# A change to a kernel

A Trainium2 kernel in Tile for eight cores. Each change is traced through the code before it is run; then its result is given, and at the end why.

## The inputs

From the reference program:

~~~python
kernel_name = 'mk_adaln_d1_jaxref_r8_506a92'
~~~

The reference program's inputs, by name, type and shape, before any split over the cores:

~~~text
L0_attn_x: bfloat16 [4, 512, 128]
L0_attn_wq: bfloat16 [128, 1024]
L0_attn_wk: bfloat16 [128, 256]
L0_attn_wv: bfloat16 [128, 256]
L0_attn_wr: bfloat16 [128, 64]
L0_attn_wo: bfloat16 [1024, 128]
L0_ffn_w_router: bfloat16 [128, 8]
L0_ffn_w_up: bfloat16 [7, 128, 512]
L0_ffn_w_gate: bfloat16 [7, 128, 512]
L0_ffn_w_down: bfloat16 [7, 512, 128]
L0_ffn_ws_up: bfloat16 [128, 512]
L0_ffn_ws_gate: bfloat16 [128, 512]
L0_ffn_ws_down: bfloat16 [512, 128]
L0_c: bfloat16 [4, 128]
L0_wmod: bfloat16 [128, 768]
~~~

## The kernel

This version passes the check below. Parts that the changes do not touch are left out, as marked.

~~~python
import math
from contextlib import ExitStack
import numpy as np
import concourse.bass as bass
from concourse import mybir
from concourse.kernels import custom_comms
DT = mybir.dt
F32, F16, BF16, F32R = DT.float32, DT.float16, DT.bfloat16, DT.float32r
ACT = mybir.ActivationFunctionType
ALU = mybir.AluOpType
AX = mybir.AxisListType
MAGIC = 12582912.0
# ... lines 13 to 25 left out
def kernel(tc, ins, outs):
# ... lines 27 to 50 left out
    with ExitStack() as es:
        cst = es.enter_context(tc.sbuf_pool(name="cst", bufs=1))
        dram = es.enter_context(tc.tile_pool(name="dram", bufs=1, space=bass.MemoryType.DRAM))
        at = es.enter_context(ExitStack())
        psW = at.enter_context(tc.psum_pool(name="psW", bufs=1))
        psS = at.enter_context(tc.psum_pool(name="psS", bufs=3))
        psR = at.enter_context(tc.psum_pool(name="psR", bufs=1))
        psO = at.enter_context(tc.psum_pool(name="psO", bufs=2))
# ... lines 59 to 62 left out
        def ps(pool, tag, shape=(128, 512), dt=F32):
            return pool.tile(list(shape), dt, name=tag, tag=tag)
        xb = cst.tile([128, 4, 128], BF16, name="xb")
        nc.sync.dma_start(out=xb[:], in_=x_in[0].rearrange("(t p) e -> p t e", p=128))
        cc = cst.tile([128, 1], BF16, name="cc")
        nc.scalar.dma_start(out=cc[:], in_=ins["L0_c"][:, :].rearrange("o e -> e o"))
        wmod = cst.tile([128, 768], BF16, name="wmod")
        nc.scalar.dma_start(out=wmod[:], in_=ins["L0_wmod"][:, :])
        k32 = cst.tile([128, 224], F32, name="k32")
# ... lines 72 to 76 left out
        wqs = cst.tile([128, 512], BF16, name="wqs")
        nc.sync.dma_start(out=wqs[:], in_=ins["L0_attn_wq"][:, :])
        wks = cst.tile([128, 128], BF16, name="wks")
        nc.sync.dma_start(out=wks[:], in_=ins["L0_attn_wk"][:, :])
        wvs = cst.tile([128, 128], BF16, name="wvs")
        nc.sync.dma_start(out=wvs[:], in_=ins["L0_attn_wv"][:, :])
        wos = cst.tile([128, 8, 128], BF16, name="wos")
# ... lines 84 to 101 left out
        def load_wd():
            for e in range(8):
                src = ins["L0_ffn_w_down"][e] if e < 7 else ins["L0_ffn_ws_down"][:, :]
                nc.sync.dma_start(out=wd[:, e], in_=src.rearrange("(c p) e -> p c e", p=128))
        id32 = k32[:, 0:128]
        theta = k32[:, 128:129]
        kma = k32[:, 129:130]
        kmb = k32[:, 130:131]
        halfpi = k32[:, 131:132]
        epsc = k32[:, 132:133]
        magc = k32[:, 133:134]
        id16 = k16[:, 0:128]
        neg16 = k16[:, 384:512]
        throw = k32[:, 136:168]
        tri16 = k16[:, 128:256]
        one16 = k16[:, 256:384]
        modc = cst.tile([128, 6], F32, name="modc")
        opc = cst.tile([128, 6], F32, name="opc")
# ... lines 120 to 122 left out
        def layernorm(wk1, src, nt, tag):
            st = wk1.tile([128, nt, 6], F32, name=tag + "st")
            mv = wk1.tile([128, nt, 2], F32, name=tag + "mv")
            sd = wk1.tile([128, nt], F32, name=tag + "sd")
            rs = wk1.tile([128, nt], F32, name=tag + "rs")
            nm = wk1.tile([128, nt], F32, name=tag + "nm")
            xn = wk1.tile([128, nt, 128], F32, name=tag + "xn")
            for t in range(nt):
                nc.vector.bn_stats(out=st[:, t, :], in_=src[:, t, :])
            for t in range(nt):
                nc.vector.bn_aggr(out=mv[:, t, :], in_=st[:, t, :])
            nc.scalar.activation(out=sd[:], in_=mv[:, :, 1], func=ACT.Sqrt, bias=epsc)
            nc.vector.reciprocal(out=rs[:], in_=sd[:])
            nc.vector.scalar_tensor_tensor(
                out=nm[:], in0=mv[:, :, 0], scalar=-1.0, in1=rs[:], op0=ALU.mult, op1=ALU.mult
            )
            for t in range(nt):
                nc.vector.tensor_scalar(
                    out=xn[:, t, :], in0=src[:, t, :], scalar1=rs[:, t : t + 1],
                    scalar2=nm[:, t : t + 1], op0=ALU.mult, op1=ALU.add,
                )
            return xn
        def transpose_mod(wk1, pt, xn, nt, ica, isa, tag, wkh=None, eng_l=nc.vector):
            for t in range(nt):
                nc.tensor.transpose(pt[:, t * 128 : (t + 1) * 128], xn[:, t, :], id32)
            n = nt * 128
            h32 = wk1.tile([128, n], F32, name=tag + "h32")
            hh = (wkh or wk1).tile([128, n], F16, name=tag + "hh")
            hl = (wkh or wk1).tile([128, n], F16, name=tag + "hl")
            nc.vector.tensor_scalar(
                out=h32[:], in0=pt[:, 0:n], scalar1=opc[:, ica : ica + 1], scalar2=modc[:, isa : isa + 1],
                op0=ALU.mult, op1=ALU.add,
            )
            nc.scalar.copy(out=hh[:], in_=h32[:])
            eng_l.tensor_tensor(out=hl[:], in0=h32[:], in1=hh[:], op=ALU.subtract)
            return h32, hh, hl
        if True:
            wkA = at.enter_context(tc.sbuf_pool(name="wkA", bufs=1))
            rq = at.enter_context(tc.sbuf_pool(name="rq", bufs=1))
            pre = ExitStack()
            wk1 = pre.enter_context(tc.sbuf_pool(name="wk1", bufs=1))
            rp = wk1
            qktt = []
            for i in range(2):
# ... lines 167 to 327 stand in the diff
                nc.scalar.activation(out=C, in_=w, func=ACT.Abs)
                nc.scalar.activation(out=C, in_=C, func=ACT.Sin, scale=-TWO_PI, bias=halfpi)
            def rope_tiles():
                return rq.tile([128, 2, 2, 512], F32R, name="stg", bufs=1)
            def rope_proj(p, dst, c0, n):
                for lh in range(2):
                    for i, hx in enumerate((hh, hl)):
                        nc.tensor.matmul(
                            out=dst[:, lh, 0:n], lhsT=wqd[:, p, lh].rearrange("p a b f -> p (a b f)"),
                            rhs=hx[:, c0 : c0 + n], start=(i == 0), stop=(i == 1),
                        )
            def rope_q(p, stg, pq, c0, n):
                C, S = cs[:, p, 0, c0 : c0 + n], cs[:, p, 1, c0 : c0 + n]
                ta = rq.tile([128, 2, n], F32, name=f"ta{n}", bufs=1)
                tb = rq.tile([128, 2, n], F32, name=f"tb{n}", bufs=1)
                q = stg[:, 0, :, c0 : c0 + n]
                for lh in range(2):
                    nc.vector.tensor_tensor(out=tb[:, lh, :], in0=pq[:, 1 - lh, 0:n], in1=S, op=ALU.mult)
                if n == 512:
                    for lh in range(2):
                        nc.vector.tensor_tensor(out=ta[:, lh, :], in0=pq[:, lh, 0:n], in1=C, op=ALU.mult)
                else:
                    nc.vector.tensor_tensor(
                        out=ta[:], in0=pq[:, :, 0:n], in1=C.unsqueeze(1).to_broadcast([128, 2, n]), op=ALU.mult
                    )
                nc.vector.tensor_tensor(out=q[:, 0, :], in0=ta[:, 0, :], in1=tb[:, 0, :], op=ALU.subtract)
                nc.vector.tensor_tensor(out=q[:, 1, :], in0=ta[:, 1, :], in1=tb[:, 1, :], op=ALU.add)
            tk = [rq.tile([128, 512], F32, name=f"tk{i}", bufs=1) for i in range(4)]
            def kparts(p):
                kv = p // 2
                return kk[:, kv, 0, :], kk[:, kv, 1, :], cs[:, p, 0, :], cs[:, p, 1, :]
            def rope_k_pool(p, stg, i):
                klo, khi, C, S = kparts(p)
                if i == 0:
                    nc.gpsimd.tensor_tensor(out=tk[0][:], in0=khi, in1=S, op=ALU.mult)
                elif i == 1:
                    nc.gpsimd.tensor_tensor(out=tk[1][:], in0=klo, in1=S, op=ALU.mult)
                elif i == 2:
                    nc.gpsimd.tensor_tensor(out=tk[2][:], in0=khi, in1=C, op=ALU.mult)
                else:
                    nc.gpsimd.tensor_tensor(out=stg[:, 1, 1, :], in0=tk[1][:], in1=tk[2][:], op=ALU.add)
            def rope_k_dve(p, stg):
                klo, khi, C, S = kparts(p)
                nc.vector.tensor_tensor(out=tk[3][:], in0=klo, in1=C, op=ALU.mult)
                nc.vector.tensor_tensor(out=stg[:, 1, 0, :], in0=tk[3][:], in1=tk[0][:], op=ALU.subtract)
            def rope_mask(p, eng=nc.sync, dst=None):
                eng.dma_start(
                    out=qktt[p % 2 if dst is None else dst][64:69].bitcast(F32),
                    in_=mk_d[20 * p : 20 * p + 20].rearrange("(r c) a n -> c a r n", c=5),
                )
            def rope_dma(p, stg, rs, eng=nc.sync, dst=None):
                qkt = qktt[p % 2 if dst is None else dst]
                for r in rs:
                    for lh in range(2):
                        eng.dma_start(
# ... lines 383 to 467 stand in the diff
            for ci, ch in enumerate(CHUNKS):
                o = QB[ci]
                for t_, jb in ch:
                    base[t_, jb] = o
                    o += 512 - 128 * jb
            PVORDER = [(0, 0), (0, 1), (0, 3), (1, 0), (1, 1), (1, 3), (0, 2), (1, 2)]
            Ps, Ys = {}, {}
            acc = wkA.tile([128, 4, 128], F32, name="acc")
            def view(P, o0, step, cnt):
                v = P[:].rearrange("p (a b) -> p a b", b=128)
                i0, k = o0 // 128, step // 128
                return v[:, i0 : i0 + k * (cnt - 1) + 1 : k, :]
# ... lines 480 to 485 left out
            def qk(u, ci):
                p, r = divmod(u, 4)
                s = r % 2
                if ci == 0:
                    Ps[u] = rp.tile([128, 2560], F32R, name="P", bufs=3)
                P = Ps[u]
                qt = qktt[p % 2]
                sp = ps(psS, "sc")
# ... lines 494 to 508 left out
            def pvm(u, lo, hi):
                p, r = divmod(u, 4)
                s, kv = r % 2, p // 2
                if lo == 0:
                    pos_[u] = ps(psO, "po")
                po, P = pos_[u], Ps[u]
# ... lines 515 to 522 left out
            def evac(u):
                p, r = divmod(u, 4)
                h, s = 2 * p + r // 2, r % 2
                po = pos_.pop(u)
# ... lines 527 to 537 left out
            def wo_mm(u, ts):
                p, r = divmod(u, 4)
                h, s = 2 * p + r // 2, r % 2
                if u not in pw_:
                    pw_[u] = psW.tile([128, 2, 512], F32, name="pw", tag="pw")
                kd = 65 if s == 0 else 128
                for t in ts:
                    nc.tensor.matmul(
                        out=pw_[u][:, t // 2, (t % 2) * 130 : (t % 2) * 130 + 130],
                        lhsT=Ys[u][0:kd, t * 128 : (t + 1) * 128], rhs=wor[s][0:kd, h, :], start=True, stop=True,
                    )
            def combine(u):
                p, r = divmod(u, 4)
                h, s = 2 * p + r // 2, r % 2
                pw = pw_.pop(u)
                Ys.pop(u)
                cf = rp.tile([128, 2, 2], F32, name="cf", bufs=2)
                den = pw[:, :, 0:260].rearrange("p a (b c) -> p a b c", c=130)[:, :, :, 128]
                nc.vector.reciprocal(out=cf[:], in_=den)
                nc.vector.tensor_tensor(
                    out=cf[:], in0=cf[:], in1=ww[:, h, s, :].rearrange("p (a b) -> p a b", b=2), op=ALU.mult
                )
                for t in range(4):
                    src = pw[:, t // 2, (t % 2) * 130 : (t % 2) * 130 + 128]
                    sc_ = cf[:, t // 2, t % 2 : t % 2 + 1]
                    if u == 0:
                        nc.vector.tensor_scalar(out=acc[:, t, :], in0=src, scalar1=sc_, scalar2=None, op0=ALU.mult)
                    else:
# ... lines 566 to 585 stand in the diff
                ngb = rp.tile([128, 128], BF16, name="ngb", bufs=1)
# ... lines 587 to 593 stand in the diff
                        pq = psR.tile([128, 2, 256], F32, name="pr", tag="pr")
                        rope_proj(p, pq, 256 * k, 256)
                        rope_q(p, st_, pq, 256 * k, 256)
                    rope_k_dve(p, st_)
                    rope_mask(p, nc.gpsimd, 1)
                    rope_dma(p, st_, range(4), nc.gpsimd, 1)
                    for r in range(4):
                        s_ = r % 2
                        for qt in range(4):
                            n = 128 * (qt + 1)
                            sx = psW.tile([128, 2, 512], F32, name="pw", tag="pw")
                            for t_ in range(2):
                                nc.tensor.matmul(
                                    out=sx[:, t_, 0:n], lhsT=qktt[1][:, 0, r, n - 128 : n],
                                    rhs=qktt[1][:, 1, r - s_ + t_, 0:n], start=True, stop=False, skip_group_check=True,
                                )
                                nc.tensor.matmul(
                                    out=sx[:, t_, n - 128 : n], lhsT=idb_[:], rhs=ngb[:], start=False, stop=True,
                                    skip_group_check=True,
                                )
                            nc.vector.tensor_reduce(
                                out=mx[:, 16 * qt + 4 * p + r : 16 * qt + 4 * p + r + 1], in_=sx[:, :, 0:n],
                                op=ALU.max, axis=AX.XY,
                            )
                nc.vector.tensor_scalar(out=mx[:], in0=mx[:], scalar1=-1.0, scalar2=None, op0=ALU.mult)
                pt = psR.tile([128, 2, 256], F32, name="pr", tag="pr")
                nc.tensor.matmul(out=pt[0:64, 0, 0:128], lhsT=mx[:], rhs=id32, start=True, stop=True)
                mt = rp.tile([64, 128], F32, name="mt", bufs=1)
                nc.vector.tensor_copy(out=mt[:], in_=pt[0:64, 0, 0:128])
                rows = mk_d[:].rearrange("(u c) a n -> u c a n", c=5)
                for qt in range(4):
                    nc.gpsimd.dma_start(
                        out=rows[:, 4, 0, 128 * qt : 128 * qt + 128], in_=mt[16 * qt : 16 * qt + 16, :]
                    )
            unsafe = nc.values_load(
                flag[0:1, 0:1],
# ... lines 630 to 646 stand in the diff
                    if live and k < 2:
                        pq = psR.tile([128, 2, 256], F32, name="pr", tag="pr")
                        rope_proj(np_, pq, 256 * k, 256)
                        if k == 0:
                            stg = rope_tiles()
                            rope_mask(np_)
                        rope_q(np_, stg, pq, 256 * k, 256)
                    if live and k == 2:
                        rope_k_dve(np_, stg)
                    for ci in range(5):
                        if u < 16:
# ... lines 658 to 666 left out
                    if live and k < 3:
                        rope_k_pool(np_, stg, k + 1)
                    if live and k == 2:
                        rope_dma(np_, stg, range(4))
                    if k == 3 and np_ < 3:
                        rope_k_pool(np_ + 1, None, 0)
                    if u == 6:
                        pg = ps(psR, "pr")
# ... lines 675 to 697 left out
                    if u == 10:
                        part = rq.tile([128, 8, 256], F32, name="part", tag="part")
# ... lines 700 to 704 left out
            with tc.collective(replica_groups=[list(range(8))], shared_outs=[recv[:]], sems=1) as cx:
                (rsem,) = cx.sems
                inc = cx.remote_dma_broadcast_einops(recv[:], part[:], remote_sem=rsem, rearrange="R p S f -> S p R f")
# ... lines 708 to 714 left out
        wk1 = es.enter_context(tc.sbuf_pool(name="wk2", bufs=1))
# ... lines 716 to 734 left out
        pr = ps(psF, "f")
# ... lines 736 to 758 left out
        def gate_up(srcs, tag):
            acts = []
            for c2 in range(2):
# ... lines 762 to 772 left out
                pa = wk1.tile([128, 512], BF16, name=f"pa{tag}{c2}")
# ... lines 774 to 776 left out
        with tc.manual_schedule(engines={mybir.EngineType.Activation}):
# ... lines 778 to 839 left out
~~~

## The check

Each version is built for the chip and then run in the instruction-level simulator with its race detector on. The run must end, and the outputs must be finite and agree with the reference within bounds. A version can fail by a data race, a semaphore race, a deadlock, NaN or inf, wrong values, a read of memory that it has not written, or a refusal by the build. The simulator fills memory that was never written with NaN and refuses most reads of bytes that still belong to an earlier tile. Tile gives a tile its slot at its first write; tiles of one tag take their slots in the order in which the code first writes them, while other ready work may be reordered; a deadlock over slots is found when the kernel is built.

## Change 1, to the kernel above

~~~diff
--- before.py
+++ after.py
@@ -167,161 +167,90 @@
                 qkt_ = wkA.tile([128, 2, 4, 512], F32R, name=f"qkt{i}")
                 nc.gpsimd.memset(qkt_[64:128].bitcast(F32), 0.0)
                 qktt.append(qkt_)
-            ec = wk1.tile([128, 1], F32, name="ec")
-            nc.scalar.activation(out=ec[:], in_=cc[:], func=ACT.Exp, scale=-1.0)
-            xn = layernorm(wk1, xb, 4, "l1")
-            nc.vector.tensor_scalar(out=ec[:], in0=ec[:], scalar1=1.0, scalar2=None, op0=ALU.add)
-            rc = wk1.tile([128, 1], F32, name="rc")
-            nc.vector.reciprocal(out=rc[:], in_=ec[:])
-            sc = wk1.tile([128, 1], F32, name="sc")
-            nc.vector.tensor_tensor(out=sc[:], in0=rc[:], in1=cc[:], op=ALU.mult)
-            sc2 = wkA.tile([128, 2], F16, name="sc2")
-            nc.vector.tensor_copy(out=sc2[:, 0:1], in_=sc[:])
-            nc.vector.tensor_tensor(out=sc2[:, 1:2], in0=sc[:], in1=sc2[:, 0:1], op=ALU.subtract)
-            pm = ps(psO, "po")
-            for j in range(6):
-                nc.tensor.matmul(
-                    out=pm[:, 2 * j : 2 * j + 2], lhsT=wmod[:, j * 128 : (j + 1) * 128], rhs=sc2[:],
-                    start=True, stop=True,
-                )
-            mod2 = wk1.tile([128, 6, 2], F32, name="mod2")
-            nc.vector.tensor_copy(out=mod2[:], in_=pm[:, 0:12].rearrange("p (a b) -> p a b", b=2))
-            nc.vector.tensor_tensor(out=modc[:], in0=mod2[:, :, 0], in1=mod2[:, :, 1], op=ALU.add)
-            nc.vector.tensor_scalar(out=opc[:], in0=modc[:], scalar1=1.0, scalar2=None, op0=ALU.add)
-            h32, hh, hl = transpose_mod(wk1, ps(psO, "po"), xn, 4, 1, 0, "a", wkA)
-            pl = ps(psR, "pr")
+            wor = [wkA.tile([128, 8, 130], F32R, name=f"wor{s}") for s in range(2)]
+            for s in range(2):
+                lo, dr = (64, 64) if s == 0 else (0, 0)
+                nc.vector.memset(wor[s][lo : lo + 64].bitcast(F32), 0.0)
+                nc.vector.memset(wor[s][:, :, 128:130].bitcast(F32), 0.0)
+                nc.vector.memset(wor[s][dr : dr + 1, :, 128:129].bitcast(F32), 1.0)
+            qmt = wk1.tile([128, 4, 8, 2, 5], F16, name="qmt")
+            nc.gpsimd.memset(qmt[:], 0.0)
             wrs32 = wk1.tile([128, 32], F32, name="wrs32")
             nc.gpsimd.tensor_copy(out=wrs32[:], in_=wrs[:])
-            for t in range(4):
-                nc.tensor.matmul(
-                    out=pl[:, t * 32 : (t + 1) * 32], lhsT=h32[:, t * 128 : (t + 1) * 128], rhs=wrs32[:],
-                    start=True, stop=True,
-                )
-            lg = wk1.tile([128, 4, 8, 4], F32, name="lg")
-            nc.vector.tensor_copy(out=lg[:].rearrange("p t h n -> p (t h n)"), in_=pl[:, 0:128])
-            m1 = wk1.tile([128, 4, 8], F32, name="m1")
-            m2 = wk1.tile([128, 4, 8], F32, name="m2")
-            qmt = wk1.tile([128, 4, 8, 2, 5], F16, name="qmt")
-            nc.gpsimd.memset(qmt[:], 0.0)
-            nc.vector.tensor_reduce(out=m1[:], in_=lg[:], op=ALU.max, axis=AX.X)
-            nc.vector.tensor_tensor(
-                out=qmt[:, :, :, 0, 0:4], in0=lg[:], in1=m1[:].unsqueeze(3).to_broadcast([128, 4, 8, 4]),
-                op=ALU.is_equal,
-            )
-            lg2 = wk1.tile([128, 4, 8, 4], F32, name="lg2")
-            nc.vector.scalar_tensor_tensor(
-                out=lg2[:], in0=qmt[:, :, :, 0, 0:4], scalar=-1e30, in1=lg[:], op0=ALU.mult, op1=ALU.add
-            )
-            nc.vector.tensor_reduce(out=m2[:], in_=lg2[:], op=ALU.max, axis=AX.X)
-            nc.vector.tensor_tensor(
-                out=qmt[:, :, :, 1, 0:4], in0=lg2[:], in1=m2[:].unsqueeze(3).to_broadcast([128, 4, 8, 4]),
-                op=ALU.is_equal,
-            )
-            mem = wk1.tile([128, 4, 8, 4], F16, name="mem")
-            nc.vector.tensor_tensor(out=mem[:], in0=qmt[:, :, :, 0, 0:4], in1=qmt[:, :, :, 1, 0:4], op=ALU.add)
-            pc = ps(psR, "pr")
-            for t in range(4):
-                for u in range(t + 1):
-                    nc.tensor.matmul(
-                        out=pc[:, t * 32 : (t + 1) * 32], lhsT=(tri16 if u == t else one16),
-                        rhs=mem[:, u].rearrange("p h n -> p (h n)"), start=(u == 0), stop=(u == t),
-                    )
-            ppt = wk1.tile([128, 4, 8, 2], F16, name="ppt")
-            sm = wk1.tile([128, 32, 2, 4], F32, name="sm")
-            nc.vector.tensor_tensor(
-                out=sm[:], in0=qmt[:].rearrange("p t h s c -> p (t h) s c")[:, :, :, 0:4],
-                in1=pc[:, 0:128].rearrange("p (a n) -> p a n", n=4).unsqueeze(2).to_broadcast([128, 32, 2, 4]),
-                op=ALU.mult,
-            )
-            with nc.allow_low_precision("integer counts up to 511 are exact in float16"):
-                nc.vector.tensor_reduce(
-                    out=ppt[:].rearrange("p t h s -> p (t h) s"), in_=sm[:], op=ALU.add, axis=AX.X
-                )
             wkd = wk1.tile([128, 2, 2, 4, 32], BF16, name="wkd")
             nc.gpsimd.tensor_copy(
                 out=wkd[:].rearrange("p a b r f -> p (a b) r f"),
                 in_=wks[:].rearrange("p (a f) -> p a f", f=32).unsqueeze(2).to_broadcast([128, 4, 4, 32]),
             )
             wqd = wkA.tile([128, 4, 2, 2, 2, 32], BF16, name="wqd")
-            def dup_wq(p):
+            for p in range(4):
                 for lh in range(2):
                     nc.gpsimd.tensor_copy(
                         out=wqd[:, p, lh],
                         in_=wqs[:].rearrange("p (h l f) -> p h l f", l=2, f=32)[:, 2 * p : 2 * p + 2, lh, :]
                         .unsqueeze(2).to_broadcast([128, 2, 2, 32]),
                     )
-            dup_wq(0)
+            osel = wk1.tile([128, 5, 10], BF16, name="osel")
+            nc.gpsimd.tensor_copy(out=osel[:].rearrange("p a b -> p (a b)"), in_=k32[:, 168:218])
+            vv = [wkA.tile([128, 4, 2, 128], F32R, name=f"vv{s}") for s in range(2)]
+            vone = wk1.tile([128, 8, 64], F32, name="vone")
+            nc.gpsimd.memset(vone[:], 0.0)
+            nc.gpsimd.memset(vone[:, :, 0:1], 1.0)
+            for s in range(2):
+                nc.gpsimd.tensor_copy(
+                    out=vv[s][:].rearrange("p t k c -> p (t k) c")[:, :, 64 - 64 * s : 128 - 64 * s], in_=vone[:]
+                )
+            for s in range(2):
+                nc.gpsimd.tensor_copy(
+                    out=wor[s][64 * s : 64 * s + 64, :, 0:128], in_=wos[64 * s : 64 * s + 64]
+                )
+            kk = wkA.tile([128, 2, 2, 512], F32, name="kk")
+            cs = wkA.tile([128, 4, 2, 512], F32, name="cs")
+            qkm = wk1.tile([80, 2, 512], F32, name="qkm")
+            mk_d = dram.tile([80, 2, 512], F32, name="mk_d")
+            sqt = wk1.tile([128, 5, 512], BF16, name="sqt")
+            flag = wkA.tile([1, 1], DT.int32, name="flag")
             ppb = wk1.tile([128, 4, 4, 32], F16, name="ppb")
             ppf = [wk1.tile([128, 4, 4, 32], F32, name=f"ppf{p}") for p in range(1, 4)]
+            ppt = wk1.tile([128, 4, 8, 2], F16, name="ppt")
+            scb = wkA.tile([128, 2, 128], F16, name="scb")
+            wdif = wkA.tile([128, 4, 8], F32, name="wdif")
+            ww = wkA.tile([128, 8, 2, 4], F32, name="ww")
+            wsum = wkA.tile([128, 4, 8], F32, name="wsum")
+            late = wkA.tile([128, 1], F32, name="late")
+            def kproj(kv, lh):
+                pk = ps(psO, "po")
+                for i, hx in enumerate((hh, hl)):
+                    nc.tensor.matmul(
+                        out=pk[:], lhsT=wkd[:, kv, lh].rearrange("p r f -> p (r f)"), rhs=hx[:],
+                        start=(i == 0), stop=(i == 1),
+                    )
+                nc.scalar.copy(out=kk[:, kv, lh, :], in_=pk[:])
+            def norm_sq(j):
+                pn = ps(psS, "sc")
+                wsrc = wqs[:, 128 * j : 128 * j + 128] if j < 4 else wks[:]
+                nc.tensor.matmul(out=pn[:], lhsT=wsrc, rhs=hh[:], start=True, stop=True)
+                nc.scalar.activation(out=sqt[:, j, :], in_=pn[:], func=ACT.Square)
             def pos_of(p):
                 src = ppt[:].rearrange("p t h s -> p t (h s)")[:, :, 4 * p : 4 * p + 4]
                 return src.unsqueeze(3).to_broadcast([128, 4, 4, 32])
-            nc.vector.tensor_copy(out=ppb[:], in_=pos_of(0))
-            for p in range(1, 4):
-                nc.gpsimd.tensor_tensor(
-                    out=ppf[p - 1][:], in0=pos_of(p),
-                    in1=throw.unsqueeze(1).unsqueeze(1).to_broadcast([128, 4, 4, 32]), op=ALU.mult,
-                )
-            for p in range(1, 4):
-                dup_wq(p)
-            pmk = ps(psO, "po")
-            for t in range(4):
+            def angle_mm(p):
+                pa = ps(psS, "sc")
+                for t in range(4):
+                    nc.tensor.matmul(
+                        out=pa[:, t * 128 : (t + 1) * 128],
+                        lhsT=(ppb if p == 0 else ppf[p - 1])[:, t].rearrange("p a f -> p (a f)"),
+                        rhs=(id16 if p == 0 else id32), start=(t == 0), stop=True, skip_group_check=True,
+                    )
+                return pa
+            def angle_red(pa):
+                a2 = wk1.tile([128, 512], F16, name="a2", bufs=2)
+                nc.vector.tensor_scalar(
+                    out=a2[:], in0=pa[:], scalar1=MAGIC, scalar2=MAGIC, op0=ALU.add, op1=ALU.subtract
+                )
                 nc.tensor.matmul(
-                    out=pmk[0:80, t * 128 : (t + 1) * 128],
-                    lhsT=qmt[:, t].rearrange("p h s c -> p (h s c)"), rhs=id16, start=True, stop=True,
-                )
-            qkm = wk1.tile([80, 2, 512], F32, name="qkm")
-            mk_d = dram.tile([80, 2, 512], F32, name="mk_d")
-            def mask_rows():
-                nc.scalar.copy(out=qkm[:, 0, :], in_=pmk[0:80, :])
-                nc.scalar.activation(
-                    out=qkm[:, 1, :], in_=pmk[0:80, :], func=ACT.Identity, scale=kma[0:80], bias=kmb[0:80]
-                )
-                nc.sync.dma_start(out=mk_d[:], in_=qkm[:])
-            kk = wkA.tile([128, 2, 2, 512], F32, name="kk")
-            def project_k(kv):
-                for lh in range(2):
-                    pk = ps(psO, "po")
-                    for i, hx in enumerate((hh, hl)):
-                        nc.tensor.matmul(
-                            out=pk[:], lhsT=wkd[:, kv, lh].rearrange("p r f -> p (r f)"), rhs=hx[:],
-                            start=(i == 0), stop=(i == 1),
-                        )
-                    nc.scalar.copy(out=kk[:, kv, lh, :], in_=pk[:])
-            cs = wkA.tile([128, 4, 2, 512], F32, name="cs")
-            def angles(p):
-                pa = ps(psS, "sc")
-                if p == 0:
-                    for t in range(4):
-                        nc.tensor.matmul(
-                            out=pa[:, t * 128 : (t + 1) * 128],
-                            lhsT=ppb[:, t].rearrange("p a f -> p (a f)"), rhs=id16, start=True, stop=True,
-                        )
-                    a1 = wk1.tile([128, 512], F32, name="a1")
-                    w = wk1.tile([128, 512], F32, name="w0")[:]
-                    nc.vector.tensor_scalar(
-                        out=a1[:], in0=pa[:], scalar1=theta, scalar2=MAGIC, op0=ALU.mult, op1=ALU.add
-                    )
-                    nc.vector.tensor_scalar(out=a1[:], in0=a1[:], scalar1=MAGIC, scalar2=None, op0=ALU.subtract)
-                    nc.vector.scalar_tensor_tensor(
-                        out=w, in0=pa[:], scalar=theta, in1=a1[:], op0=ALU.mult, op1=ALU.subtract
-                    )
-                else:
-                    for t in range(4):
-                        nc.tensor.matmul(
-                            out=pa[:, t * 128 : (t + 1) * 128],
-                            lhsT=ppf[p - 1][:, t].rearrange("p a f -> p (a f)"), rhs=id32,
-                            start=(t == 0), stop=True, skip_group_check=True,
-                        )
-                    a2 = wk1.tile([128, 512], F16, name="a2", bufs=2)
-                    nc.vector.tensor_scalar(
-                        out=a2[:], in0=pa[:], scalar1=MAGIC, scalar2=MAGIC, op0=ALU.add, op1=ALU.subtract
-                    )
-                    nc.tensor.matmul(
-                        out=pa[:], lhsT=neg16, rhs=a2[:], start=False, stop=True, skip_group_check=True
-                    )
-                    w = pa[:]
-                return w
+                    out=pa[:], lhsT=neg16, rhs=a2[:], start=False, stop=True, skip_group_check=True
+                )
             def sincos(p, w):
                 C, S = cs[:, p, 0, :], cs[:, p, 1, :]
                 nc.scalar.activation(out=S, in_=w, func=ACT.Sin, scale=TWO_PI)
@@ -383,85 +312,197 @@
                             out=qkt[32 * lh : 32 * lh + 32, :, r, :].bitcast(F32),
                             in_=stg[32 * r : 32 * r + 32, :, lh, :].bitcast(F32),
                         )
-            osel = wk1.tile([128, 5, 10], BF16, name="osel")
-            nc.gpsimd.tensor_copy(out=osel[:].rearrange("p a b -> p (a b)"), in_=k32[:, 168:218])
-            sqt = wk1.tile([128, 5, 512], BF16, name="sqt")
-            nrm = psW.tile([128, 2, 512], F32, name="pw", tag="pw")
-            def norms(j):
-                pn = ps(psS, "sc")
-                wsrc = wqs[:, 128 * j : 128 * j + 128] if j < 4 else wks[:]
-                nc.tensor.matmul(out=pn[:], lhsT=wsrc, rhs=hh[:], start=True, stop=True)
-                nc.scalar.activation(out=sqt[:, j, :], in_=pn[:], func=ACT.Square)
-                nc.tensor.matmul(
-                    out=nrm[0:10, 0, :], lhsT=osel[:, j, :], rhs=sqt[:, j, :], start=(j == 0), stop=(j == 4)
-                )
-            flag = wkA.tile([1, 1], DT.int32, name="flag")
-            def norm_flag():
+            with tc.manual_schedule(
+                engines={mybir.EngineType.PE, mybir.EngineType.Activation, mybir.EngineType.DVE}
+            ):
+                ec = wk1.tile([128, 1], F32, name="ec")
+                rc = wk1.tile([128, 1], F32, name="rc")
+                sc = wk1.tile([128, 1], F32, name="sc")
+                sc2 = wkA.tile([128, 2], F16, name="sc2")
+                st = wk1.tile([128, 4, 6], F32, name="st")
+                mv = wk1.tile([128, 4, 2], F32, name="mv")
+                sd = wk1.tile([128, 4], F32, name="sd")
+                rs = wk1.tile([128, 4], F32, name="rs")
+                nm = wk1.tile([128, 4], F32, name="nm")
+                xn = wk1.tile([128, 4, 128], F32, name="xn")
+                h32 = wk1.tile([128, 512], F32, name="h32")
+                hh = wkA.tile([128, 512], F16, name="hh")
+                hl = wkA.tile([128, 512], F16, name="hl")
+                nc.scalar.activation(out=ec[:], in_=cc[:], func=ACT.Exp, scale=-1.0)
+                for t in range(4):
+                    nc.vector.bn_stats(out=st[:, t, :], in_=xb[:, t, :])
+                for t in range(4):
+                    nc.vector.bn_aggr(out=mv[:, t, :], in_=st[:, t, :])
+                nc.scalar.activation(out=sd[:], in_=mv[:, :, 1], func=ACT.Sqrt, bias=epsc)
+                nc.vector.tensor_scalar(out=ec[:], in0=ec[:], scalar1=1.0, scalar2=None, op0=ALU.add)
+                nc.vector.reciprocal(out=rc[:], in_=ec[:])
+                nc.vector.tensor_tensor(out=sc[:], in0=rc[:], in1=cc[:], op=ALU.mult)
+                nc.vector.tensor_copy(out=sc2[:, 0:1], in_=sc[:])
+                nc.vector.tensor_tensor(out=sc2[:, 1:2], in0=sc[:], in1=sc2[:, 0:1], op=ALU.subtract)
+                pm = ps(psO, "po")
+                for j in range(6):
+                    nc.tensor.matmul(
+                        out=pm[:, 2 * j : 2 * j + 2], lhsT=wmod[:, j * 128 : (j + 1) * 128], rhs=sc2[:],
+                        start=True, stop=True,
+                    )
+                nc.vector.reciprocal(out=rs[:], in_=sd[:])
+                nc.vector.scalar_tensor_tensor(
+                    out=nm[:], in0=mv[:, :, 0], scalar=-1.0, in1=rs[:], op0=ALU.mult, op1=ALU.mult
+                )
+                pt = ps(psO, "po")
+                for t in range(4):
+                    if t % 2 == 0:
+                        nc.vector.tensor_scalar(
+                            out=xn[:, t, :], in0=xb[:, t, :], scalar1=rs[:, t : t + 1],
+                            scalar2=nm[:, t : t + 1], op0=ALU.mult, op1=ALU.add,
+                        )
+                    else:
+                        nc.scalar.activation(
+                            out=xn[:, t, :], in_=xb[:, t, :], func=ACT.Identity, scale=rs[:, t : t + 1],
+                            bias=nm[:, t : t + 1],
+                        )
+                    nc.tensor.transpose(pt[:, t * 128 : (t + 1) * 128], xn[:, t, :], id32)
+                mod2 = wk1.tile([128, 6, 2], F32, name="mod2")
+                nc.vector.tensor_copy(out=mod2[:], in_=pm[:, 0:12].rearrange("p (a b) -> p a b", b=2))
+                nc.vector.tensor_tensor(out=modc[:], in0=mod2[:, :, 0], in1=mod2[:, :, 1], op=ALU.add)
+                nc.vector.tensor_scalar(out=opc[:], in0=modc[:], scalar1=1.0, scalar2=None, op0=ALU.add)
+                nc.vector.tensor_scalar(
+                    out=h32[:], in0=pt[:], scalar1=opc[:, 1:2], scalar2=modc[:, 0:1], op0=ALU.mult, op1=ALU.add
+                )
+                pl = ps(psR, "pr")
+                for t in range(4):
+                    nc.tensor.matmul(
+                        out=pl[:, t * 32 : (t + 1) * 32], lhsT=h32[:, t * 128 : (t + 1) * 128], rhs=wrs32[:],
+                        start=True, stop=True,
+                    )
+                nc.scalar.copy(out=hh[:], in_=h32[:])
+                nc.vector.tensor_tensor(out=hl[:], in0=h32[:], in1=hh[:], op=ALU.subtract)
+                for j in range(3):
+                    norm_sq(j)
+                kproj(0, 0)
+                lg = wk1.tile([128, 4, 8, 4], F32, name="lg")
+                lg2 = wk1.tile([128, 4, 8, 4], F32, name="lg2")
+                m1 = wk1.tile([128, 4, 8], F32, name="m1")
+                m2 = wk1.tile([128, 4, 8], F32, name="m2")
+                mem = wk1.tile([128, 4, 8, 4], F16, name="mem")
+                nc.vector.tensor_copy(out=lg[:].rearrange("p t h n -> p (t h n)"), in_=pl[:, 0:128])
+                nc.vector.tensor_reduce(out=m1[:], in_=lg[:], op=ALU.max, axis=AX.X)
+                nc.vector.tensor_tensor(
+                    out=qmt[:, :, :, 0, 0:4], in0=lg[:], in1=m1[:].unsqueeze(3).to_broadcast([128, 4, 8, 4]),
+                    op=ALU.is_equal,
+                )
+                nc.vector.scalar_tensor_tensor(
+                    out=lg2[:], in0=qmt[:, :, :, 0, 0:4], scalar=-1e30, in1=lg[:], op0=ALU.mult, op1=ALU.add
+                )
+                nc.vector.tensor_reduce(out=m2[:], in_=lg2[:], op=ALU.max, axis=AX.X)
+                nc.vector.tensor_tensor(
+                    out=qmt[:, :, :, 1, 0:4], in0=lg2[:], in1=m2[:].unsqueeze(3).to_broadcast([128, 4, 8, 4]),
+                    op=ALU.is_equal,
+                )
+                nc.vector.tensor_tensor(
+                    out=mem[:], in0=qmt[:, :, :, 0, 0:4], in1=qmt[:, :, :, 1, 0:4], op=ALU.add
+                )
+                nc.vector.tensor_tensor(out=wdif[:], in0=m2[:], in1=m1[:], op=ALU.subtract)
+                pc = ps(psR, "pr")
+                for t in range(4):
+                    for u in range(t + 1):
+                        nc.tensor.matmul(
+                            out=pc[:, t * 32 : (t + 1) * 32], lhsT=(tri16 if u == t else one16),
+                            rhs=mem[:, u].rearrange("p h n -> p (h n)"), start=(u == 0), stop=(u == t),
+                        )
+                pmk = ps(psO, "po")
+                for t in range(4):
+                    nc.tensor.matmul(
+                        out=pmk[0:80, t * 128 : (t + 1) * 128],
+                        lhsT=qmt[:, t].rearrange("p h s c -> p (h s c)"), rhs=id16, start=True, stop=True,
+                    )
+                nc.scalar.copy(out=qkm[:, 0, :], in_=pmk[0:80, :])
+                nc.scalar.activation(
+                    out=qkm[:, 1, :], in_=pmk[0:80, :], func=ACT.Identity, scale=kma[0:80], bias=kmb[0:80]
+                )
+                nc.sync.dma_start(out=mk_d[:], in_=qkm[:])
+                kproj(0, 1)
+                for j in range(3, 5):
+                    norm_sq(j)
+                sm = wk1.tile([128, 32, 2, 4], F32, name="sm")
+                nc.vector.tensor_tensor(
+                    out=sm[:], in0=qmt[:].rearrange("p t h s c -> p (t h) s c")[:, :, :, 0:4],
+                    in1=pc[:, 0:128].rearrange("p (a n) -> p a n", n=4).unsqueeze(2).to_broadcast([128, 32, 2, 4]),
+                    op=ALU.mult,
+                )
+                with nc.allow_low_precision("integer counts up to 511 are exact in float16"):
+                    nc.vector.tensor_reduce(
+                        out=ppt[:].rearrange("p t h s -> p (t h) s"), in_=sm[:], op=ALU.add, axis=AX.X
+                    )
+                nc.vector.tensor_copy(out=ppb[:], in_=pos_of(0))
+                for p in range(1, 4):
+                    nc.gpsimd.tensor_tensor(
+                        out=ppf[p - 1][:], in0=pos_of(p),
+                        in1=throw.unsqueeze(1).unsqueeze(1).to_broadcast([128, 4, 4, 32]), op=ALU.mult,
+                    )
+                junk = wk1.tile([128, 1], F32, name="junk")
+                nc.scalar.activation(out=junk[:], in_=ppt[:, 0, 0, 0:1], func=ACT.Sin, scale=0.001)
+                pa0 = angle_mm(0)
+                a1 = wk1.tile([128, 512], F32, name="a1")
+                w0 = wk1.tile([128, 512], F32, name="w0")
+                nc.vector.tensor_scalar(
+                    out=a1[:], in0=pa0[:], scalar1=theta, scalar2=MAGIC, op0=ALU.mult, op1=ALU.add
+                )
+                nc.vector.tensor_scalar(out=a1[:], in0=a1[:], scalar1=MAGIC, scalar2=None, op0=ALU.subtract)
+                nc.vector.scalar_tensor_tensor(
+                    out=w0[:], in0=pa0[:], scalar=theta, in1=a1[:], op0=ALU.mult, op1=ALU.subtract
+                )
+                pq0 = psW.tile([128, 2, 512], F32, name="pw", tag="pw")
+                rope_proj(0, pq0, 0, 512)
+                stg0 = rope_tiles()
+                pa1 = angle_mm(1)
+                sincos(0, w0[:])
+                angle_red(pa1)
+                nrm = ps(psR, "pr")
+                for j in range(5):
+                    nc.tensor.matmul(
+                        out=nrm[0:10, :], lhsT=osel[:, j, :], rhs=sqt[:, j, :], start=(j == 0), stop=(j == 4)
+                    )
+                for i in range(4):
+                    rope_k_pool(0, stg0, i)
+                rope_q(0, stg0, pq0, 0, 512)
+                pa2 = angle_mm(2)
+                sincos(1, pa1[:])
                 mxn = wk1.tile([10, 1], F32, name="mxn")
                 okn = wk1.tile([10, 1], F16, name="okn")
-                nc.vector.tensor_reduce(out=mxn[:], in_=nrm[0:10, 0, :], op=ALU.max, axis=AX.X)
+                nc.vector.tensor_reduce(out=mxn[:], in_=nrm[0:10, :], op=ALU.max, axis=AX.X)
                 nc.vector.tensor_scalar(out=okn[:], in0=mxn[:], scalar1=NORM2_SAFE, scalar2=None, op0=ALU.is_le)
                 pf = ps(psO, "po")
                 nc.tensor.matmul(out=pf[0:1, 0:1], lhsT=okn[:], rhs=one16[0:10, 0:1], start=True, stop=True)
+                angle_red(pa2)
                 nc.vector.tensor_scalar(out=flag[:], in0=pf[0:1, 0:1], scalar1=9.5, scalar2=None, op0=ALU.is_lt)
-            junk = wk1.tile([128, 1], F32, name="junk")
-            w0 = angles(0)
-            with tc.manual_schedule(engines={mybir.EngineType.Activation}):
-                project_k(0)
-                for j in range(2):
-                    norms(j)
-                mask_rows()
-                for j in range(2, 5):
-                    norms(j)
-                norm_flag()
-                pq0 = psW.tile([128, 2, 512], F32, name="pw", tag="pw")
-                nc.scalar.activation(out=junk[:], in_=ppt[:, 0, 0, 0:1], func=ACT.Sin, scale=0.001)
-                rope_proj(0, pq0, 0, 512)
-                stg0 = rope_tiles()
-                sincos(0, w0)
-                for i in range(4):
-                    rope_k_pool(0, stg0, i)
-                rope_q(0, stg0, pq0, 0, 512)
                 rope_k_dve(0, stg0)
-                rope_dma(0, stg0, range(4))
-                load_wd()
-                project_k(1)
-                for p in range(1, 4):
-                    sincos(p, angles(p))
-            vv = [wkA.tile([128, 4, 2, 128], F32R, name=f"vv{s}") for s in range(2)]
-            vone = wk1.tile([128, 8, 64], F32, name="vone")
-            nc.gpsimd.memset(vone[:], 0.0)
-            nc.gpsimd.memset(vone[:, :, 0:1], 1.0)
-            for s in range(2):
-                nc.gpsimd.tensor_copy(
-                    out=vv[s][:].rearrange("p t k c -> p (t k) c")[:, :, 64 - 64 * s : 128 - 64 * s], in_=vone[:]
-                )
-            pv = ps(psO, "po")
-            scb = wkA.tile([128, 2, 128], F16, name="scb")
-            for i in range(2):
-                nc.vector.tensor_scalar(
-                    out=scb[:, i, :], in0=one16, scalar1=sc2[:, i : i + 1], scalar2=None, op0=ALU.mult
-                )
-            for t in range(4):
-                for i, hx in enumerate((hh, hl)):
-                    nc.tensor.matmul(
-                        out=pv[:, t * 128 : (t + 1) * 128], lhsT=hx[:, t * 128 : (t + 1) * 128], rhs=wvs[:],
-                        start=(i == 0), stop=(i == 1),
-                    )
-            for s in range(2):
-                nc.scalar.copy(
-                    out=vv[s][:].rearrange("p t k c -> p (t k) c")[:, :, 64 * s : 64 * s + 64],
-                    in_=pv[:].rearrange("p (a d) -> p a d", d=64),
-                )
-            wdif = wkA.tile([128, 4, 8], F32, name="wdif")
-            nc.vector.tensor_tensor(out=wdif[:], in0=m2[:], in1=m1[:], op=ALU.subtract)
-            late = wkA.tile([128, 1], F32, name="late")
-            nc.vector.tensor_scalar(out=late[:], in0=cs[:, 3, 0, 0:1], scalar1=0.0, scalar2=None, op0=ALU.mult)
+                sincos(2, pa2[:])
+                pa3 = angle_mm(3)
+                angle_red(pa3)
+                sincos(3, pa3[:])
+                pv = ps(psO, "po")
+                for t in range(4):
+                    for i, hx in enumerate((hh, hl)):
+                        nc.tensor.matmul(
+                            out=pv[:, t * 128 : (t + 1) * 128], lhsT=hx[:, t * 128 : (t + 1) * 128], rhs=wvs[:],
+                            start=(i == 0), stop=(i == 1),
+                        )
+                for s in range(2):
+                    nc.scalar.copy(
+                        out=vv[s][:].rearrange("p t k c -> p (t k) c")[:, :, 64 * s : 64 * s + 64],
+                        in_=pv[:].rearrange("p (a d) -> p a d", d=64),
+                    )
+                nc.scalar.activation(out=wdif[:], in_=wdif[:], func=ACT.Exp)
+                kproj(1, 0)
+                kproj(1, 1)
+                for i in range(2):
+                    nc.vector.tensor_scalar(
+                        out=scb[:, i, :], in0=one16, scalar1=sc2[:, i : i + 1], scalar2=None, op0=ALU.mult
+                    )
+            load_wd()
             pre.close()
             rp = at.enter_context(tc.sbuf_pool(name="rp", bufs=2))
-            wor = [wkA.tile([128, 8, 130], F32R, name=f"wor{s}") for s in range(2)]
-            ww = wkA.tile([128, 8, 2, 4], F32, name="ww")
-            wsum = wkA.tile([128, 4, 8], F32, name="wsum")
             QB = [0, 512, 1024, 1536, 2048]
             CHUNKS = (((0, 0),), ((0, 1), (0, 3)), ((1, 0),), ((1, 1), (1, 3)), ((0, 2), (1, 2)))
             base = {}
@@ -566,20 +607,6 @@
                         nc.vector.scalar_tensor_tensor(
                             out=acc[:, t, :], in0=src, scalar=sc_, in1=acc[:, t, :], op0=ALU.mult, op1=ALU.add
                         )
-            for s in range(2):
-                lo, dr = (64, 64) if s == 0 else (0, 0)
-                nc.vector.memset(wor[s][lo : lo + 64].bitcast(F32), 0.0)
-                nc.vector.memset(wor[s][:, :, 128:130].bitcast(F32), 0.0)
-                nc.vector.memset(wor[s][dr : dr + 1, :, 128:129].bitcast(F32), 1.0)
-                nc.gpsimd.tensor_copy(
-                    out=wor[s][64 * s : 64 * s + 64, :, 0:128], in_=wos[64 * s : 64 * s + 64]
-                )
-            nc.scalar.activation(out=wdif[:], in_=wdif[:], func=ACT.Exp, bias=late[:])
-            nc.vector.tensor_scalar(out=wsum[:], in0=wdif[:], scalar1=1.0, scalar2=None, op0=ALU.add)
-            nc.vector.reciprocal(out=ww[:, :, 0, :], in_=wsum[:].rearrange("p t h -> p h t"))
-            nc.vector.tensor_tensor(
-                out=ww[:, :, 1, :], in0=wdif[:].rearrange("p t h -> p h t"), in1=ww[:, :, 0, :], op=ALU.mult
-            )
             def true_max():
                 mx = rp.tile([128, 64], F32, name="mx", bufs=1)
                 idb_ = rp.tile([128, 128], BF16, name="idbx", bufs=1)
@@ -587,7 +614,7 @@
                 nc.vector.tensor_copy(out=idb_[:], in_=id16)
                 nc.vector.tensor_scalar(out=ngb[:], in0=tri16, scalar1=-1e30, scalar2=None, op0=ALU.mult)
                 for p in range(4):
-                    st_ = rope_tiles()
+                    st_ = rq.tile([128, 2, 2, 512], F32R, name="stf", tag="part", bufs=1)
                     for i in range(4):
                         rope_k_pool(p, st_, i)
                     for k in range(2):
@@ -630,17 +657,24 @@
                 engines=[mybir.EngineType.PE, mybir.EngineType.DVE, mybir.EngineType.Pool],
                 min_val=0, max_val=1,
             )
-            with tc.If(unsafe > 0):
+            with tc.If(unsafe > 0, preferred_fallthrough_block=False):
                 true_max()
             stg = stg0
-            rope_mask(0)
             with tc.manual_schedule(
                 engines={
                     mybir.EngineType.PE, mybir.EngineType.Activation, mybir.EngineType.SP,
                     mybir.EngineType.DVE, mybir.EngineType.Pool,
                 }
             ):
+                rope_dma(0, stg0, (0,))
+                rope_mask(0)
+                rope_dma(0, stg0, (1, 2, 3))
                 rope_k_pool(1, None, 0)
+                nc.vector.tensor_scalar(out=wsum[:], in0=wdif[:], scalar1=1.0, scalar2=None, op0=ALU.add)
+                nc.vector.reciprocal(out=ww[:, :, 0, :], in_=wsum[:].rearrange("p t h -> p h t"))
+                nc.vector.tensor_tensor(
+                    out=ww[:, :, 1, :], in0=wdif[:].rearrange("p t h -> p h t"), in1=ww[:, :, 0, :], op=ALU.mult
+                )
                 for u in range(18):
                     np_, k = u // 4 + 1, u % 4
                     live = np_ < 4 and u < 16
~~~

### Trace

1. Hunks, in order.
 - Hunk 1 (line 167): moves the `wor` memsets, `vv`, `wqd`, `wkd`, `qmt` and `osel` ahead of the compute, allocates `ww`, `wsum`, `wdif`, `late` early, and splits `angles` into `angle_mm` and `angle_red`.
 - Hunk 2 (line 383): one `tc.manual_schedule` over PE, Activation and DVE. It touches PSUM tags `po`, `sc`, `pr`, `pw`, with `nrm` moved from `pw` to `pr`. The `rope_dma(0, stg0, range(4))` leaves, and `load_wd()` follows the block.
 - Hunk 3 (line 566): removes the `wor` fill and the `wsum`/`ww` computation from there.
 - Hunk 4 (line 587): the `true_max` staging tile becomes `stf`, tag `part`.
 - Hunk 5 (line 630): adds `preferred_fallthrough_block=False`; `rope_dma(0, stg0, ...)`, `rope_mask(0)` and `ww` go into the second manual block.

2. PSUM banks. `psW` [128,2,512] F32 takes 2, `psS` 3, `psR` 1, `psO` 2: 8 of 8. `nrm = ps(psR, "pr")` is [128,512] F32, 2 KiB, one bank, the same size as `pr`'s [128,2,256] tiles. It fits.

3. Can tag `po` (2 slots) deadlock, now that three engines run in written order? First writes on PE: `pm`(0), `pt`(1), k00(0), `pmk`(1), k01(0), `pf`(1), `pv`(0), k10(1), k11(0).
 - k00 needs the `mod2` copy out of `pm`; DVE reaches it after xn 0 and 2, which need no later matmul.
 - `pmk` needs the `h32` read of `pt`, and `h32` precedes k00 anyway.
 - `pf` needs both ACT reads of `pmk`, written before the k01 copy on ACT.
 - k10 needs the `flag` read of `pf`. DVE order is okn, `angle_red(pa2)`, flag; PE order is `pa2`, `pf`, the `neg16` matmul on `pa2`. The a2 write waits only for `pa2`, issued before `pf`, so both queues advance.
 - k11 needs the two `vv` copies of `pv`, which precede Exp and the k10 copy on ACT.
 Every wait points backwards.

4. Tag `sc`, 3 slots: sq0(0), sq1(1), sq2(2), sq3(0), sq4(1), pa0(2), pa1(0), pa2(1), pa3(2). sq3 waits for Square 0, pa0 for Square 2, pa1 for Square 3, pa2 for Square 4; all Squares stand ahead of `junk` on ACT. pa3 waits for the DVE `w0` read of pa0, ahead of the first `angle_red`. No cycle. `a2` has bufs=2: its third write waits for the first `neg16` matmul, already behind on PE.

5. Tags `pr` and `pw`. `pl`, `pc`, `nrm` share one slot: `pc` waits for the `lg` copy, and also needs `mem` after it; `nrm` waits for the `sm` read. DVE issues `sm` before `w0`, and PE reaches `nrm` after pa1's `neg16`, whose a2 follows `sm`. `pq0` is now the first `pw` tile; its reader `rope_q` needs `sincos(0)`, which needs only `w0`. Later `pw` users come after `rope_q`. Closed.

6. Does accumulation hold? `angle_mm` now uses `start=(t == 0)` for p=0 too. t=0 clears the whole bank's bits, so columns 128 to 511 find clear bits and overwrite, as the Trainium skill's PSUM page states for a matmul without the first flag; the later `neg16` matmul with `start=False` adds on set bits. pa0 takes no correction. `nrm` runs j=0..4 in a row with start at 0 and stop at 4, nothing between in that bank. `pc` groups are also sequential: group t ends before t+1 clears bits. Values agree with the earlier form.

7. New operands. xn for t=1,3 is `nc.scalar.activation(... func=ACT.Identity, scale=rs[:, t : t + 1], bias=nm[...])`: [128,1] pointers, which ScalarE takes; it computes x·rs+nm, as the DVE form does. Pool reads `qmt`, `ppt`, `kk`, `cs`, `k32`, `wos`, all SBUF. `sincos(1, pa1[:])` has ACT reading PSUM, legal. The `okn`, `sqt`, `hh` dtypes match the removed code.

8. Names. `rope_proj` reads `hh, hl`, bound in the manual block before its first call; `norm_sq`, `kproj` likewise. `qmt` gets its memset on Pool before the two `is_equal` writes, so column 4 is zero for `pmk`. `vv` halves: cols 64-64s..128-64s from `vone`, the other half from `pv`. `wor` s=0: rows 64..127 zeroed, rows 0..63 cols 0..127 from `wos`, cols 128..129 zeroed, then row 64's ones; s=1 mirrored. All bytes written.

9. `late` is allocated and its printed write, the `tensor_scalar`, is removed. Its printed reader, `bias=late[:]`, is removed too; the new Exp has no bias. Several elided ranges could hold another read, but none is printed. Exp still follows the Sins on ACT because that engine keeps written order.

10. Does `stg0` survive `true_max`? It is now read by `rope_dma(0, stg0, ...)` after the `If`. Had `true_max` still called `rope_tiles()` with bufs=1, its first write would wait for a later release. The line `name="stf", tag="part", bufs=1` takes another slot: 2·2·512·4 = 8192 B, equal to `part` 8·256·4 = 8192 B, so `rq` does not grow. The four `stf` tiles cycle: the i=3 Pool write for p+1 waits for the Pool-queue DMAs of p, issued earlier. `part` comes at u=10, later still.

11. The `If` body writes `qktt[1]`, `tk` and `mk_d`; `stg0` is untouched, and `rope_k_dve(0, stg0)` has already consumed `tk[0]`. Afterwards `rope_mask(0)` reads `mk_d` and writes rows 64..68 of `qktt[0]`, while `rope_dma` writes rows 0..63; no overlap. The first loop `rope_tiles()` write at u=0 waits for the `stg0` DMAs, which stand earlier on SP. No cycle.

12. wk1 reuse: `pre.close()` comes after `kproj(1,1)`, the last `wkd` user. `wdif`, `wsum`, `ww`, `scb`, `sc2`, `flag` are in `wkA`, so the moved `ww` lines read live bytes; `ww` is complete on DVE before any `combine`. The tiles in `wk1` and `wkA` are nearly the same set as before.

13. `preferred_fallthrough_block=False` is a builder option whose handling no printed line shows; it reads as a branch-layout choice and leaves the condition alone.

14. Forecast: nothing found. The riskiest access is the post-`If` read of `stg0`, closed by `tag="part"` on `stf`; next is the three-engine fixed order, closed by the slot walk of steps 3 to 5. What remains is the unseen `If` option and any elided read of `late`. The version should pass.

Verdict before the run: it passes the check (chance of passing: 80 in 100).

### Result

The version passed the check.

## Why change 1 passed

A near version deadlocked:

~~~text
concourse.bass_interp.DeadlockException: Deadlock detected!
Tile stg_478 (needed by I-472, BassTileConditionalBlock from kernel.py::660) is waiting for a slot of tag 'stg' (without tag= or offset=, a tile's tag is its name) of pool 'rq' (bufs=1); all of that tag's slots are held by stg_360.
If the tiles on a line above must be live at the same time, raise bufs= for their tag or give some of them another tag.
Core 0, ins I-1035, InstDMACopy from kernel.py::303 deadlocked waiting for instruction I-1030, InstDMACopy from kernel.py::652 to complete in instruction I-1035
[cut]
~~~

From that version to this one:

~~~diff
--- before.py
+++ after.py
@@ -615,5 +615,5 @@
                 nc.vector.tensor_scalar(out=ngb[:], in0=tri16, scalar1=-1e30, scalar2=None, op0=ALU.mult)
                 for p in range(4):
-                    st_ = rope_tiles()
+                    st_ = rq.tile([128, 2, 2, 512], F32R, name="stf", tag="part", bufs=1)
                     for i in range(4):
                         rope_k_pool(p, st_, i)
~~~

The riskiest spot is the staging tile. Tag `stg` of `rq` has one slot (`bufs=1`), held by `stg0`. The old code issued `rope_dma(0, stg0, range(4))` before the `If`, so the last readers of `stg0` preceded `true_max()` and the arm's `rope_tiles()` could get the slot. The change moves those reads after the `If` (`rope_dma(0, stg0, (0,))`, then `(1, 2, 3)`), and `(1, 2, 3)` stands in SP's written order behind `rope_mask(0)`, which reads the `mk_d` that the arm writes, so `stg0` must stay live across the whole arm.

`st_ = rq.tile([128, 2, 2, 512], F32R, name="stf", tag="part", bufs=1)` takes the arm's tile off that tag. It shares the slot of `part`: 2·2·512·4 = 8·256·4 = 8192 B per partition. `part` is allocated only at `u == 10`, well after the arm.

The near version kept `rope_tiles()`. Its message says `stg_478`, needed by conditional block I-472, waits for tag `stg`, all held by `stg_360`. The release of `stg0` needs DMAs after the block, and the block needs the release. `stg_360` is `stg0`, the only `stg` tile that the printed code makes before the block. The I-1035 on I-1030 line is part of the cycle: `rope_mask(0)` reading `mk_d`, waiting for the arm's `nc.gpsimd.dma_start` into `rows`, with `rope_dma(0, stg0, (1, 2, 3))` behind it in SP's written order. The deciding rule, one slot per `bufs=1` tag, comes from the code and the message.

The trace in hindsight. The forecast was right. Step 10 decided it: it named the wait that `rope_tiles()` would have met in `true_max`, and the 8192 B sizes recount. The slot walks of steps 3 to 5 also recount: nine `po` writes over two slots, nine `sc` writes over three.

One detail of step 7 is false: it lists `qmt` among the tiles that Pool reads, but the printed Pool code only writes it, with a memset. `qmt` lies in SBUF either way, so nothing turned on it. 

Step 13 assumed that `preferred_fallthrough_block=False` only steers layout; step 9 left open a hidden read of `late`. The pass shows that neither broke the simulated run. Whether the inputs took the `unsafe` arm is not printed. A chip run is not run.

To carry over. When the last reads of a `bufs=1` tile move past an `If`, check that nothing inside the arm first-writes another tile of the same tag; a tile given another tile's `bufs=1` tag must share with one not live there.
